# Weight-magnitude sums split between ScalarE and VectorE with per-matrix thresholds, a reversed ternary order on GpSimd, and an unrolled TensorE block loop

A Trainium2 kernel in raw Bass, reviewed for correctness before it was run.

## The reference

~~~python
import numpy as np
import jax
import jax.numpy as jnp
def _softmax(x, axis=-1):
    return jax.nn.softmax(x, axis=axis)
def _gelu(x):
    return jax.nn.gelu(x, approximate=True)
def _silu(x):
    return jax.nn.silu(x)
def _sigmoid(x):
    return jax.nn.sigmoid(x)
def _layernorm(x, axis=-1, eps=1e-05):
    m = jnp.mean(x, axis=axis, keepdims=True)
    v = jnp.var(x, axis=axis, keepdims=True)
    return (x - m) / jnp.sqrt(v + eps)
def _scatter_add(tgt, idx, src, axis=0):
    return tgt.at[idx].add(src)
def _segment_sum(src, seg, n):
    return jax.ops.segment_sum(src, seg, n)
kernel_name = 'mk_decoder_postln_d1_seqx_r4_5ae26f'
def setup_inputs(seed: int=0):
    np.random.seed(seed)
    _w = jnp.asarray
    def _rec_inputs():
        import jax
        import jax.numpy as jnp
        _rk = jax.random.key(seed)
        x = -0.0002928 + 1 * jax.random.normal(jax.random.fold_in(_rk, 1), (16, 112, 256), jnp.float32)
        _lenS = 112 - jax.random.randint(jax.random.fold_in(_rk, 7), (16,), 0, max(1, 112 // 4) + 1, jnp.int32)
        _lenS2 = 375 - jax.random.randint(jax.random.fold_in(_rk, 8), (16,), 0, max(1, 375 // 4) + 1, jnp.int32)
        _ctx_768P = jax.random.normal(jax.random.fold_in(_rk, 11), (16, 16, 192), jnp.float32)
        _ctx_768c = jax.random.dirichlet(jax.random.fold_in(_rk, 511), 0.3 * jnp.ones((16,), jnp.float32), (16, 375))
        _ctx_768t = jnp.einsum('bsk,bkd->bsd', _ctx_768c, _ctx_768P)
        _ctx_768t = _ctx_768t * jax.lax.rsqrt(jnp.mean(jnp.square(_ctx_768t)) + 1e-12) * 0.953939
        ctx_768 = 2.09791e-05 + 1.00001 * (_ctx_768t + 0.3 * jax.random.normal(jax.random.fold_in(_rk, 611), (16, 375, 192), jnp.float32))
        return (x, ctx_768)
    x, ctx_768 = _rec_inputs()
    def _L0_attn_setup():
        import jax, jax.numpy as jnp
        import numpy as np
        NUM_HEADS = 16
        GROUP_SIZE = 4
        DIM = 256
        HEAD_DIM = DIM // NUM_HEADS
        NUM_GROUPS = max(1, NUM_HEADS // GROUP_SIZE)
        SCALE = HEAD_DIM ** (-0.5)
        key = jax.random.key(seed)
        k1, k2, k3, k4, k5 = jax.random.split(key, 5)
        B, T = (1, 1024)
        x = jax.random.normal(k1, (B, T, DIM), dtype=jnp.float32)
        Wq = jax.random.normal(k2, (DIM, NUM_HEADS * HEAD_DIM), dtype=jnp.float32) * DIM ** (-0.5)
        Wk = jax.random.normal(k3, (DIM, NUM_GROUPS * HEAD_DIM), dtype=jnp.float32) * DIM ** (-0.5)
        Wv = jax.random.normal(k4, (DIM, NUM_GROUPS * HEAD_DIM), dtype=jnp.float32) * DIM ** (-0.5)
        Wo = jax.random.normal(k5, (NUM_HEADS * HEAD_DIM, DIM), dtype=jnp.float32) * DIM ** (-0.5)
        return {'x': x, 'Wq': Wq, 'Wk': Wk, 'Wv': Wv, 'Wo': Wo}
    _L0_attn_all = _L0_attn_setup()
    _L0_attn_in = {k: v for k, v in _L0_attn_all.items() if k in ('Wq', 'Wk', 'Wv', 'Wo')}
    del _L0_attn_all
    def _L0_xattn_setup():
        import jax, jax.numpy as jnp
        import numpy as np
        HEADS = 8
        DIM_HEAD = 128
        ATTN_MATRIX_SCALE = 1.5
        SCALE = DIM_HEAD ** (-0.5)
        def _split_heads(t):
            b, n, _ = t.shape
            t = t.reshape(b, n, HEADS, DIM_HEAD)
            return t.transpose(2, 0, 1, 3).reshape(HEADS, b * n, DIM_HEAD)
        key = jax.random.key(seed)
        ks = jax.random.split(key, 7)
        b, n, m = (2, 512, 512)
        qd, cd, inner = (256, 192, HEADS * DIM_HEAD)
        x = jax.random.normal(ks[0], (b, n, qd), dtype=jnp.float32)
        context = jax.random.normal(ks[1], (b, m, cd), dtype=jnp.float32)
        Wq = jax.random.normal(ks[2], (qd, inner), dtype=jnp.float32) * qd ** (-0.5)
        Wk = jax.random.normal(ks[3], (cd, inner), dtype=jnp.float32) * cd ** (-0.5)
        Wv = jax.random.normal(ks[4], (cd, inner), dtype=jnp.float32) * cd ** (-0.5)
        Wout = jax.random.normal(ks[5], (inner, qd), dtype=jnp.float32) * inner ** (-0.5)
        bout = jnp.zeros((qd,), dtype=jnp.float32)
        return {'x': x, 'context': context, 'Wq': Wq, 'Wk': Wk, 'Wv': Wv, 'Wout': Wout, 'bout': bout}
    _L0_xattn_all = _L0_xattn_setup()
    _L0_xattn_in = {k: v for k, v in _L0_xattn_all.items() if k in ('Wq', 'Wk', 'Wv', 'Wout', 'bout')}
    del _L0_xattn_all
    def _L0_ffn_setup():
        import jax, jax.numpy as jnp
        import numpy as np
        EMB = 256
        FF = 4 * EMB
        def _ternary(w):
            scale = jnp.maximum(jnp.mean(jnp.abs(w)), 1e-08)
            w_t = jnp.clip(jnp.round(w / scale), -1.0, 1.0)
            return w + jax.lax.stop_gradient(w_t - w)
        key = jax.random.key(seed)
        kx, k1, k2, kb1, kb2 = jax.random.split(key, 5)
        x = jax.random.normal(kx, (4, 512, EMB), dtype=jnp.float32)
        lim1 = 1.0 / np.sqrt(EMB)
        lim2 = 1.0 / np.sqrt(FF)
        W1 = jax.random.uniform(k1, (FF, EMB), jnp.float32, -lim1, lim1)
        b1 = jax.random.uniform(kb1, (FF,), jnp.float32, -lim1, lim1)
        W2 = jax.random.uniform(k2, (EMB, FF), jnp.float32, -lim2, lim2)
        b2 = jax.random.uniform(kb2, (EMB,), jnp.float32, -lim2, lim2)
        return {'x': x, 'W1': W1, 'b1': b1, 'W2': W2, 'b2': b2}
    _L0_ffn_all = _L0_ffn_setup()
    _L0_ffn_in = {k: v for k, v in _L0_ffn_all.items() if k in ('W1', 'b1', 'W2', 'b2')}
    del _L0_ffn_all
    return {'x': x, 'ctx_768': ctx_768, 'L0_attn_Wq': _L0_attn_in['Wq'], 'L0_attn_Wk': _L0_attn_in['Wk'], 'L0_attn_Wv': _L0_attn_in['Wv'], 'L0_attn_Wo': _L0_attn_in['Wo'], 'L0_xattn_Wq': _L0_xattn_in['Wq'], 'L0_xattn_Wk': _L0_xattn_in['Wk'], 'L0_xattn_Wv': _L0_xattn_in['Wv'], 'L0_xattn_Wout': _L0_xattn_in['Wout'], 'L0_xattn_bout': _L0_xattn_in['bout'], 'L0_ffn_W1': _L0_ffn_in['W1'], 'L0_ffn_b1': _L0_ffn_in['b1'], 'L0_ffn_W2': _L0_ffn_in['W2'], 'L0_ffn_b2': _L0_ffn_in['b2']}
def reference(x, ctx_768, L0_attn_Wq, L0_attn_Wk, L0_attn_Wv, L0_attn_Wo, L0_xattn_Wq, L0_xattn_Wk, L0_xattn_Wv, L0_xattn_Wout, L0_xattn_bout, L0_ffn_W1, L0_ffn_b1, L0_ffn_W2, L0_ffn_b2):
    import jax
    import jax.numpy as jnp
    def _L0_attn_ref(x, Wq, Wk, Wv, Wo):
        import jax, jax.numpy as jnp
        import numpy as np
        NUM_HEADS = 16
        GROUP_SIZE = 4
        DIM = 256
        HEAD_DIM = DIM // NUM_HEADS
        NUM_GROUPS = max(1, NUM_HEADS // GROUP_SIZE)
        SCALE = HEAD_DIM ** (-0.5)
        B, T, C = x.shape
        rep = NUM_HEADS // NUM_GROUPS
        q = (x @ Wq).reshape(B, T, NUM_HEADS, HEAD_DIM)
        k = (x @ Wk).reshape(B, T, NUM_GROUPS, HEAD_DIM)
        v = (x @ Wv).reshape(B, T, NUM_GROUPS, HEAD_DIM)
        k = jnp.repeat(k, rep, axis=2)
        v = jnp.repeat(v, rep, axis=2)
        scores = jnp.einsum('bqhd,bkhd->bhqk', q, k) * SCALE
        weights = jax.nn.softmax(scores, axis=-1)
        out = jnp.einsum('bhqk,bkhd->bqhd', weights, v)
        out = out.reshape(B, T, NUM_HEADS * HEAD_DIM)
        return out @ Wo
    def _L0_xattn_ref(x, context, Wq, Wk, Wv, Wout, bout):
        import jax, jax.numpy as jnp
        import numpy as np
        HEADS = 8
        DIM_HEAD = 128
        ATTN_MATRIX_SCALE = 1.5
        SCALE = DIM_HEAD ** (-0.5)
        def _split_heads(t):
            b, n, _ = t.shape
            t = t.reshape(b, n, HEADS, DIM_HEAD)
            return t.transpose(2, 0, 1, 3).reshape(HEADS, b * n, DIM_HEAD)
        b, n, _ = x.shape
        qh = _split_heads(jnp.einsum('bnq,qi->bni', x, Wq))
        kh = _split_heads(jnp.einsum('bmc,ci->bmi', context, Wk))
        vh = _split_heads(jnp.einsum('bmc,ci->bmi', context, Wv))
        sim = jnp.einsum('hid,hjd->hij', qh, kh) * SCALE
        mean = jnp.mean(sim, axis=-1, keepdims=True)
        sim = (sim - mean) * ATTN_MATRIX_SCALE + mean
        attn = jax.nn.softmax(sim, axis=-1)
        out = jnp.einsum('hij,hjd->hid', attn, vh)
        out = out.reshape(HEADS, b, n, DIM_HEAD).transpose(1, 2, 0, 3)
        out = out.reshape(b, n, HEADS * DIM_HEAD)
        return jnp.einsum('bni,iq->bnq', out, Wout) + bout
    def _L0_ffn_ref(x, W1, b1, W2, b2):
        import jax, jax.numpy as jnp
        import numpy as np
        EMB = 256
        FF = 4 * EMB
        def _ternary(w):
            scale = jnp.maximum(jnp.mean(jnp.abs(w)), 1e-08)
            w_t = jnp.clip(jnp.round(w / scale), -1.0, 1.0)
            return w + jax.lax.stop_gradient(w_t - w)
        h = jnp.einsum('bsd,fd->bsf', x, _ternary(W1)) + b1
        h = jax.nn.gelu(h, approximate=False)
        out = jnp.einsum('bsf,df->bsd', h, _ternary(W2)) + b2
        return out
    x = _layernorm(x + _L0_attn_ref(x, L0_attn_Wq, L0_attn_Wk, L0_attn_Wv, L0_attn_Wo), axis=-1)
    x = _layernorm(x + _L0_xattn_ref(x, ctx_768, L0_xattn_Wq, L0_xattn_Wk, L0_xattn_Wv, L0_xattn_Wout, L0_xattn_bout), axis=-1)
    x = _layernorm(x + _L0_ffn_ref(x, L0_ffn_W1, L0_ffn_b1, L0_ffn_W2, L0_ffn_b2), axis=-1)
    return x
_drawn_inputs = setup_inputs
def setup_inputs(seed=0):
    import zlib
    import numpy as np
    out = dict(_drawn_inputs(seed))
    spreads = {'L0_xattn_bout': (0.0, 0.1)}
    factors = {'L0_ffn_b1': 24.129, 'L0_ffn_b2': 64.0}
    for name, (base, spread) in spreads.items():
        noise = np.random.default_rng([zlib.crc32(name.encode()), seed]).standard_normal(out[name].shape)
        drawn = base * np.exp(spread * noise) if base else spread * noise
        out[name] = jnp.asarray(drawn.astype(out[name].dtype))
    for name, factor in factors.items():
        out[name] = (out[name] * factor).astype(out[name].dtype)
    return out
~~~

## The kernel before

This version passed the check below.

Parts that the change does not touch are left out, as marked.

~~~python
from contextlib import ExitStack
import concourse.bass as bass
from concourse import mybir
F32 = mybir.dt.float32
F16 = mybir.dt.float16
ALU = mybir.AluOpType
ACT = mybir.ActivationFunctionType
AX = mybir.AxisListType
P = 128
NB, T, D = 16, 112, 256
NT = NB * T
NH_S, NG, DH_S = 16, 4, 16
NJ = NH_S // NG
DPAD = 32
SC, CD = 375, 192
NKEY = NB * SC
NH, DH = 8, 128
INNER = NH * DH
FF = 4 * D
LN_EPS = 1e-5
WSCALE = 32.0
NKT = -(-NKEY // P)
LAST_KEYS = NKEY - (NKT - 1) * P
NKP = NKT * P
GT = 4
NGRP = -(-NKT // GT)
QB = 256
NQB = NT // QB
QT = QB // P
KC = GT * P
QC = 448
NQC = NT // QC
VW = 2 * DH + 1
OW = DH + 1
VS = 2 * DH + 8
V_LO, V_HI, V_ONE, V_SUM = slice(0, DH), slice(DH, 2 * DH), slice(2 * DH, VW), slice(DH, VW)
O_AT = (DH, 2 * DH + 16)
SIM_SCALE = 1.5 * DH ** -0.5
LIFT = 5.545177444479562 / SIM_SCALE
WA_Q, WA_K, WA_V = 0, NJ * P, NJ * P + P
WA_N = WA_V + NG * DH_S
CH = 1000
W12 = D * FF // P
WP = W12 // 4
NBLK = NH * NQB
NF_ALL = NBLK * NGRP
LEAD, SLOTS = 17, 16
SUB_AHEAD, EXP_AHEAD, NEH, NEL = 4, 3, 4, 4
LAST_S = NGRP - 1
MAX_S = (NGRP - 1) - (LEAD - NGRP)
MAIN_G = 9
MAIN_T = MAIN_G * GT
NW = 12
def build(nc, xT, x, WA, Wo, ctxT, Wq, Wk, Wv, Wout, bout, W1T, b1, W2T, b2, o_dram, out):
    with ExitStack() as top:
        base = -(-nc.sbuf_base // 32) * 32
        SBUF = nc.sbuf_usable_end // 32 * 32 - base
        top.enter_context(nc.sbuf_tensor("slab", [P, SBUF // 4], F32))
        def at(off, name, shape, dt):
            return nc.alloc_sbuf_tensor_at(name, shape, dt, offset=base + off)
        def sem(name):
            return top.enter_context(nc.semaphore(name))
        psum = top.enter_context(nc.psum_tensor("psum", [P, 8, 512], F32))
        CTX = 15616
        WREG = CTX + 3 * NKP * 2
        VREG2 = WREG + 2 * NW * 256
        VREG_SIZE, VTAIL_SIZE = MAIN_T * VS * 2, (NKT - MAIN_T) * VS * 2
        KREG = VREG2 + VREG_SIZE
        VREG = KREG + 2 * NKP * 2
        VTAIL = VREG + VREG_SIZE
        QREG = VTAIL + VTAIL_SIZE + 48
        RING = QREG + 2048
        EREG = RING + SLOTS * 4096
        RUN = EREG + (NEH + NEL) * 2048
        SMALL = RUN + 2048
# ... lines 76 to 94 left out
        NRAW = len(raw)
        wout_hi, wout_lo = [at(VREG + 8192 + i * 4096, n, [P, NH, D], F16) for i, n in enumerate(("wout_hi", "wout_lo"))]
        w_dram = nc.dram_tensor("w_scratch", (NH, P, NW * DH), F16, kind="Internal").ap()
        t_dram = nc.dram_tensor("t_scratch", (4, P, W12), F16, kind="Internal").ap()
# ... lines 99 to 112 left out
        NTP = NT + 16
# ... lines 114 to 124 left out
        attT = at(EREG + 11104, "attT", [P, 2, T], F32)
        wo32 = [at(o, f"wo{i}", [P, D], F32) for i, o in enumerate((RING + 11 * 4096 + 3072, RING + 43392))]
        rden = at(RUN, "rden", [P, 2, T], F32)
        mx = [at(SMALL + 32 * r, f"mx{r}", [T, 2, 8], F16) for r in range(2)]
        low_rows = at(SMALL + 64, "low_rows", [P, 1], F32)
        neg16 = at(SMALL + 96, "neg16", [T, T], F16)
        ones48 = at(SMALL + 320, "ones48", [T, 3 * DH_S], F32)
        w1_32 = stage[0][:, :, :].rearrange("p k n -> p (k n)")
        wout32 = stage[1][:, :, :].rearrange("p k n -> p (k n)")
        wsplit = at(VREG2, "wsplit", [P, 2, W12], F16)
        w2_32 = at(VREG2 + 8192, "w2_32", [P, W12], F32)
        t12 = at(VREG + 8192, "t12", [P, 2, W12], F16)
        below = at(VREG, "below", [P, W12], F16)
        ones = at(EREG + 15584, "ones", [P, P], F32)
        sum_p = at(SMALL + 512, "sum_p", [P, 8], F32)
        scale, above_of, below_of = [at(SMALL + 544 + 32 * i, n, [P, 2], F32)
                                     for i, n in enumerate(("scale", "above_of", "below_of"))]
        s_w1, s_w2, s_wout = sem("a_w1"), sem("a_w2"), sem("a_wout")
        s_abs, s_total, s_t, s_tern, s_wl = sem("a_abs"), sem("a_total"), sem("a_t"), sem("a_ternary"), sem("a_wout_lo")
        s_tsave = sem("a_late_saved")
        SUMS = {6: 1, 7: 0}
        assert VREG + 23552 <= QREG and RING + 12 * NTP * 2 <= RING + 43392 and NTP * 24 <= 43392
        s_x, s_wa, s_wo, s_res = [sem(f"a_x{c}") for c in range(NQC)], sem("a_wa"), sem("a_wo"), sem("a_res")
        s_xh, s_xa, s_xs = sem("a_xh"), sem("a_xa"), sem("a_xs")
        s_stage = [sem(f"a_stage{r}") for r in range(2)]
        s_staged = sem("a_staged")
        s_const, s_g, s_prep, s_zero, s_split = sem("a_const"), sem("a_g"), sem("a_prep"), sem("a_zero"), sem("a_split")
        s_mask = sem("a_mask")
        s_pj, s_ph, s_pl, s_kd = sem("a_pj"), sem("a_ph"), sem("a_pl"), sem("a_kd")
        s_vj, s_v = sem("a_vj"), sem("a_v")
        def rows_of(c):
            return (NJ, 0, 1, 2, 3) if c < NQC - 1 else (NJ, 2, 3, 0, 1)
        (h_s, h_mx, h_st, h_exp, h_av, h_rd, h_nrm, h_wop, h_add, h_bn) = [
# ... lines 158 to 161 left out
        NORMS = {11: (0, 1), 12: (2, 3), 13: (4, 5), 14: (6, 7), 15: (8, 9)}
        STATS = {8: 0, 10: 1, 13: 2}
        START = {b: [("k", b - 2)] for b in range(2, NB - 2)}
        START[13] += [("q", 0)]
        START[14] = [("q", 1)]
        N_START = NGRP + 2
        LATE_NORMS = {i: i + 9 for i in range(1, 7)}
# ... lines 169 to 197 left out
        LATE, LOW_AHEAD = NF_ALL - 14, 2
# ... lines 199 to 213 left out
        V_TAIL = {2: 9, 4: 10, 6: 11}
        V_NEXT = [{2: 0, 4: 1, 6: 2}, {2: 3, 6: 4}, {2: 5, 6: 6}, {2: 7, 6: 8}]
        FILL_TAIL = {7: 9, 9: 10}
        K_NEXT = [{9: 0, 10: 1}, {0: 2, 1: 3, 3: 4, 4: 5, 9: 6, 10: 7}, {0: 8, 1: 9, 3: 10, 4: 11}]
# ... lines 218 to 242 left out
        ORDER = [(n, s) for n in range(-2, NBLK) for s in range(NGRP) if (n, s) >= (-2, NGRP - LEAD % NGRP)]
        SIDES = [(n, s, side_of(n, s)) for n, s in ORDER if side_of(n, s) is not None]
        DONE = {task: i + 1 for i, (n, s, task) in enumerate(SIDES)}
        def side_number(n, s):
            return sum((m, t) < (n, s) for m, t, task in SIDES)
        HEAD_SIDES = side_number(2 * NQB, 0) - side_number(NQB, 0)
# ... lines 249 to 258 left out
        TAIL = NF_ALL - 15
        O_TURN = {3 * i: i for i in range(5)}
        BIASED = {6 + 2 * i: i for i in range(5)}
        O_PROJECT = {3 * i + 3 + x: (i, range(*w)) for i in range(4) for x, w in enumerate(((0, 3), (3, 6), (6, 8)))}
        NTL, NF = NT // P, FF // P
        FIRST = (0, 4, 8, 12, NTL)
# ... lines 265 to 301 left out
        with nc.Block() as block:
            @block.tensor
            def _(pe):
# ... lines 305 to 473 left out
                def start_task(b, x):
                    what, index = START[b][x]
                    number = start_number(b, x)
                    if number:
                        pe.wait_ge(st_free, number)
                    if what == "k":
                        pe.wait_ge(s_staged, 3 + min(-(-(index + 1) * KC // CH), NKEY // CH))
# ... lines 481 to 484 left out
                def self_attention():
# ... lines 486 to 496 left out
                    for b in range(NB):
                        norms = NORMS[b] if b in NORMS else ()
                        if b == 0:
                            pe.wait_ge(s_pl, 5 * NQC - 2)
                        scores_turned(b, 0)
                        if b == 0:
                            project_values(0)
                            pe.wait_ge(s_pl, 5 * NQC)
                            pe.wait_ge(s_kd, 4 * NQC)
                        if b + 1 < NB:
                            self_scores(b + 1, 0)
                        if b:
                            weighted_v(b - 1)
                        if b == 8:
                            pe.wait_ge(s_abs, 9)
                            pe.matmul(psum[:, 6, 0:8], lhsT=ones[:, :], rhs=sum_p[:, :],
                                      start=True, stop=True).then_inc(s_total, 1)
                        scores_turned(b, 1)
                        if b + 1 < NB:
                            self_scores(b + 1, 1)
                        if b == 0:
                            project_values(1)
                        if norms:
                            norm_transposes(norms[0])
                        if b in START:
                            start_task(b, 0)
                        if b:
                            project(b - 1)
# ... lines 525 to 528 left out
                    weighted_v(NB - 1)
                def side(n, s, past, number):
                    what, index, h = side_of(n, s)
                    bank = side_bank(n, s)
                    if bank < 7 and n >= 0:
                        pe.wait_ge(s_free, number - 1)
                        pe.wait_ge(s_olo, past * NQB + n)
                    elif n >= 0:
                        pe.wait_ge(s_free, number)
                    elif number > 1:
                        pe.wait_ge(s_free, number - 1)
                    elif number == 1:
                        pe.wait_ge(h_add, NB)
# ... lines 542 to 559 left out
                def o_transposes(i):
# ... lines 561 to 563 left out
                    else:
                        pe.wait_ge(s_max, NF_ALL - NBLK)
                        pe.wait_ge(s_ident2, 2)
                    for h in range(NH):
                        mm = pe.transpose(psum[:, h // 4, (h % 4) * P:(h % 4 + 1) * P], raw[i % NRAW][:, h, :],
                                          ident2[:, :])
                    mm.then_inc(t_tr, 1)
                def o_project(i, heads=range(NH)):
                    p = i // 2
                    if heads[0] == 0:
# ... lines 574 to 600 left out
                def up(c, turns):
                    pe.wait_ge(t_yl, pairs_before(c + 1))
                    n_cols = columns(c)
                    for f in turns:
                        turn = c * NF + f
                        if turn >= 3:
                            pe.wait_ge(t_ge, turn - 2)
                        for n, (k, y) in enumerate([(k, y) for k in range(2) for y in (yT_hi, yT_lo)]):
                            mm = pe.matmul(psum[:, 2 + turn % 3, 0:n_cols], lhsT=w1t[:, k, f * P:(f + 1) * P],
# ... lines 610 to 631 left out
                def step(n, s, past=0):
# ... lines 633 to 656 left out
                    if turn in O_TURN:
                        o_transposes(O_TURN[turn])
                def blocks(first, last, past=0):
                    for n in range(first, last):
                        for s in range(NGRP):
                            step(n, s, past)
                self_attention()
                pe.wait_ge(st_free, N_START)
                for i, (f, n, s) in enumerate(steps()[0:LEAD]):
                    if i < 2:
                        pe.wait_ge((h_mx, h_exp)[i], 2 * NB)
                    if (n, s) == (-1, 10):
                        pe.wait_ge(l_lo, NB)
                    step(n, s)
                    if i == 0:
                        project(NB - 1)
                    if i in LATE_NORMS:
                        norm_transposes(LATE_NORMS[i])
                pe.wait_ge(s_init, 3)
                blocks(0, 2 * NQB)
                with pe.Fori(0, NH // 2 - 2) as pairs:
                    blocks(2 * NQB, 4 * NQB, pairs * 2)
                blocks((NH - 2) * NQB, NBLK)
                o_transposes(5)
                o_project(4)
                o_transposes(6)
                n_transposes(0)
                o_project(5)
                o_transposes(7)
                n_transposes(1)
                o_project(6)
                for c in range(2):
                    i = 4 * c + 8
                    up(c, range(0, 4))
                    o_transposes(i)
# ... lines 692 to 718 left out
            def _(a):
# ... lines 720 to 728 left out
                def exp_half(f):
# ... lines 730 to 733 left out
                    a.activation(e_hi[f % NEH][:, 0:n], ring[:, f % SLOTS, 0:n], ACT.Exp,
                                 scale=SIM_SCALE).then_inc(s_hi, 1)
                def exp_full(f):
                    slot = ring[:, f % SLOTS, 0:cols_of(f % NGRP)]
                    a.wait_ge(s_sub, f + 1)
                    if f % 2 == 0:
                        a.wait_ge(s_hi, f // 2 + 1)
                    a.activation(slot, slot, ACT.Exp, scale=SIM_SCALE).then_inc(s_exp, 1)
                def high_half(n, s, number):
                    what, index, h = side_of(n, s)
                    bank = side_bank(n, s)
                    a.wait_ge(s_side, number + 1)
                    if what == "q":
                        dst, src = q_hi[:, index % 2, :], psum[:, bank, 0:QB]
# ... lines 748 to 750 left out
                    else:
# ... lines 752 to 755 left out
                        src = psum[:, bank, 0:t * DH].rearrange("p (g d) -> p g d", g=t)
                    a.activation(dst, src, ACT.Copy, scale=1 / WSCALE).then_inc(s_half, 1)
                def store_output(n):
                    a.wait_ge(s_den, n + 1)
                    if n > 0:
                        a.wait_ge(s_od, n * 16)
                    for t in range(QT):
                        a.activation(o_buf[:, t, :], psum[:, 4 + n % 2, O_AT[t]:O_AT[t] + DH], ACT.Copy,
                                     scale=o_den[:, t:t + 1]).then_inc(s_oev, 1)
                def split_weights():
                    a.wait_ge(s_wa, 16)
                    for k in range(2):
                        a.activation(wa_hi[:, k, 0:WA_V].rearrange("p (m u d) -> p m u d", u=2, d=DH_S),
                                     wa32[:, k, 0:WA_V].rearrange("p (m e) -> p m e", e=DPAD)[:, :, 0:DH_S]
                                     .unsqueeze(2).broadcast_to([P, NJ * NG + NG, 2, DH_S]),
                                     ACT.Copy, scale=WSCALE).then_inc(s_split, 1)
                    a.activation(wa_hi[:, :, WA_V:WA_N], wa32[:, :, WA_V:WA_N], ACT.Copy,
                                 scale=WSCALE).then_inc(s_split, 1)
                def high_x(c):
                    cols = slice(c * QC, (c + 1) * QC)
                    a.wait_ge(s_x[c], 16)
                    a.activation(yT_hi[:, :, cols], x32[:, :, cols], ACT.Copy).then_inc(s_xa, 1)
                def evacuate_chunk(c):
                    cols = slice(c * QC, (c + 1) * QC)
                    a.wait_ge(s_pj, c * 5 + 1)
                    a.activation(kc_hi[:, cols], psum[:, NJ, 0:QC], ACT.Copy, scale=1 / WSCALE).then_inc(s_ph, 1)
                    a.wait_ge(s_ph, c * 5 + 1)
                    for g in range(NG):
                        of = slice(g * DPAD, (g + 1) * DPAD)
                        a.activation(kb_hi[of, g, cols], kc_hi[of, cols], ACT.Copy).then_inc(s_kd, 1)
                    for i, j in enumerate(rows_of(c)[1:]):
                        a.wait_ge(s_pj, c * 5 + i + 2)
                        a.activation(qs[:, j, cols], psum[:, j, 0:QC], ACT.Copy,
                                     scale=low_rows[:, 0:1]).then_inc(s_ph, 1)
                def exp_weights(b, r):
                    u = 2 * b + r
# ... lines 792 to 794 left out
                    a.activation(prob[u % 3][:, :, :, :].rearrange("p g j t -> p g (j t)"), psum[0:T, 2:4, 0:NJ * T],
                                 ACT.Exp, scale=DH_S ** -0.5).then_inc(h_exp, 1)
                def roots(i):
                    of = rstd[:, 4 * i:4 * i + 4]
# ... lines 799 to 802 left out
                    a.activation(yT_hi[:, :, batch_tokens(b)],
                                 psum[:, 6, 0:2 * T].rearrange("p (k t) -> p k t", k=2),
                                 ACT.Copy).then_inc(l_hi, 1)
                def start_task(b, x):
                    what, index = START[b][x]
                    a.wait_ge(st_full, start_number(b, x) + 1)
                    if what == "q":
                        dst, src = q_hi[:, index, :], psum[:, 7, 0:QB]
                    else:
                        n = tiles_of(index) * P
                        dst, src = k_hi[:, index * KC:index * KC + n], psum[:, 7, 0:n]
                    a.activation(dst, src, ACT.Copy, scale=1 / WSCALE).then_inc(st_hi, 1)
                def self_attention():
                    split_weights()
                    for c in range(1, NQC):
                        high_x(c)
                    a.wait_ge(s_mask, 2)
                    a.wait_ge(s_zero, 5)
                    for c in range(NQC):
                        evacuate_chunk(c)
                    for b in range(NB):
                        norms = NORMS[b] if b in NORMS else ()
                        exp_weights(b, 0)
                        if b - 1 in STATS:
                            roots(STATS[b - 1])
                        exp_weights(b, 1)
                        if norms:
                            norm_high(norms[0])
                        if b in START:
                            start_task(b, 0)
                        if norms:
                            norm_high(norms[1])
                        if b in START and len(START[b]) > 1:
                            start_task(b, 1)
                def o_high(i):
                    a.wait_ge(t_tr, i + 1)
                    if i >= 2:
                        a.wait_ge(t_wp, i - 1)
                    a.activation(oT_hi[i % 2][:, :, :].rearrange("p (c h) t -> p c (h t)", c=2), psum[:, 0:2, :],
                                 ACT.Copy).then_inc(t_hi, 1)
                def second_root(c):
                    of = inv2[:, FIRST[c]:FIRST[c + 1]]
                    a.wait_ge(t_ag, FIRST[c + 1] + 2 * c + 1)
                    a.activation(of, of, ACT.Sqrt).then_inc(t_sq, 1)
                def third_root(c):
                    of = inv3[:, FIRST[c]:FIRST[c + 1]]
                    a.wait_ge(t_ag3, FIRST[c + 1] + 2 * c + 1)
# ... lines 850 to 854 left out
                def gelu(c, turns):
                    n_cols = columns(c)
                    for f in turns:
                        turn = c * NF + f
                        src = psum[:, 2 + turn % 3, 0:n_cols]
                        a.wait_ge(t_f1, turn + 1)
                        if turn >= 3:
                            a.wait_ge(t_hl, turn - 2)
                        ins = a.activation(h32[turn % 3][:, 0:n_cols], src, ACT.Gelu, bias=b1s[:, f:f + 1])
                        if f == 0 and c >= 2:
# ... lines 865 to 897 left out
                def third_norms(c):
                    a.wait_ge(t_shift, c)
                    for i in tiles(c):
                        a.activation(res2[:, i, :], res2[:, i, :], ACT.Identity, bias=shift3[:, i:i + 1],
                                     scale=inv3[:, i:i + 1]).then_inc(t_n3a, 1)
                a.wait_ge(s_bias, 16)
                o_high(5)
# ... lines 905 to 937 left out
            def _(v):
# ... lines 939 to 1019 left out
                def mask():
# ... lines 1021 to 1023 left out
                    v.wait_ge(s_mask, 1)
                    v.tensor_scalar(low_rows[:, :], low_rows[:, :], 1 / WSCALE, None, ALU.mult).then_inc(s_mask, 1)
                def negative():
                    v.tensor_scalar(neg16[:, :], ident[0:T, 0:T], -1.0, None, ALU.mult).then_inc(s_mask, 1)
                def evacuate_chunk(c):
                    cols = slice(c * QC, (c + 1) * QC)
                    v.wait_ge(s_ph, c * 5 + 1)
                    v.scalar_tensor_tensor(kc_lo[:, cols], psum[:, NJ, 0:QC], 1 / WSCALE, kc_hi[:, cols],
                                           ALU.mult, ALU.subtract).then_inc(s_pl, 1)
                    for i, j in enumerate(rows_of(c)[1:]):
                        v.wait_ge(s_ph, c * 5 + i + 2)
                        v.scalar_tensor_tensor(qs[:, j, cols], psum[:, j, 0:QC], 1 / WSCALE,
                                               qs[:, j, cols], ALU.mult, ALU.subtract).then_inc(s_pl, 1)
                def evacuate_values(half):
                    v.wait_ge(s_vj, half + 1)
                    v.tensor_scalar(vs[:, 0:NB * NG * DPAD].rearrange("t (b g e) -> t b g e", b=NB, g=NG)
                                    [:, half * 8:half * 8 + 8, :, DH_S:DPAD],
                                    psum[0:T, values_bank(half), 0:512].rearrange("p (b g d) -> p b g d", b=8, g=NG),
                                    1 / WSCALE, None, ALU.mult).then_inc(s_v, 1)
                def maxima(b, r):
                    u = 2 * b + r
# ... lines 1045 to 1047 left out
                    v.tensor_reduce(mx[b % 2][:, r, :].rearrange("p (j g) -> p j g", j=2),
                                    psum[0:T, maxima_bank(u):maxima_bank(u) + 2, 0:NG * T].rearrange(
                                        "p j (g t) -> p j g t", g=NG),
                                    AX.X, ALU.max).then_inc(h_mx, 1)
                def normalise(b):
                    out_t = [psum[:, 4, half * 2 * T:(half + 1) * 2 * T].rearrange("p (jj t) -> p jj t", jj=2)
# ... lines 1054 to 1059 left out
                    if b:
                        v.wait_ge(h_wop, b)
                    v.tensor_tensor(attT[:, :, :], out_t[0], rden[:, :, :], ALU.mult).then_inc(h_nrm, 1)
                def residual(b):
                    v.wait_ge(h_wop, b + 1)
                    v.tensor_tensor(res[:, b, :], psum[0:T, 5, 0:D], res[:, b, :], ALU.add).then_inc(h_add, 1)
                    v.wait_ge(h_add, b + 1)
                    v.bn_stats(stats[:, b, :], res[:, b, :]).then_inc(h_bn, 1)
                def statistics(i):
# ... lines 1069 to 1072 left out
                    of = slice(4 * i, 4 * i + 4)
                    v.tensor_scalar(rstd[:, of], meanvar[:, of, 1], LN_EPS, None, ALU.add).then_inc(s_agg, 1)
                def inverse(i):
                    of = rstd[:, 4 * i:4 * i + 4]
# ... lines 1077 to 1082 left out
                                    psum[:, 6, 0:2 * T].rearrange("p (k t) -> p k t", k=2),
                                    yT_hi[:, :, batch_tokens(b)], ALU.subtract).then_inc(l_lo, 1)
                def start_task(b, x):
                    what, index = START[b][x]
                    v.wait_ge(st_hi, start_number(b, x) + 1)
                    if what == "q":
                        ins = low_part(q_hi[:, index, :], q_lo[:, index, :], psum[:, 7, 0:QB])
                    else:
                        n = tiles_of(index) * P
                        cols = slice(index * KC, index * KC + n)
                        ins = low_part(k_hi[:, cols], k_lo[:, cols], psum[:, 7, 0:n])
                    ins.then_inc(st_free, 1)
                def weight_sums(i):
                    v.wait_ge((s_w1, s_w2)[i], 16)
                    for x in range(4):
                        v.tensor_reduce(sum_p[:, 4 * i + x:4 * i + x + 1], (w1_32, w2_32)[i][:, x * WP:(x + 1) * WP],
                                        AX.X, ALU.add, apply_absolute_value=True).then_inc(s_abs, 1)
                def thresholds():
                    v.wait_ge(s_total, 1)
                    v.wait_ge(s_abs, 9)
                    v.tensor_reduce(sum_p[:, 0:2], psum[:, 6, 0:8].rearrange("p (w x) -> p w x", w=2),
                                    AX.X, ALU.add).then_inc(s_t, 1)
                    v.wait_ge(s_t, 1)
                    v.tensor_scalar(scale[:, :], sum_p[:, 0:2], 1.0 / (D * FF), 1e-8,
                                    ALU.mult, ALU.max).then_inc(s_t, 1)
                    v.wait_ge(s_t, 2)
                    v.tensor_scalar(above_of[:, :], scale[:, :], 0.5, None, ALU.mult).then_inc(s_t, 1)
                    v.tensor_scalar(below_of[:, :], scale[:, :], -0.5, None, ALU.mult).then_inc(s_t, 1)
                def self_attention():
                    v.memset(ones[:, :], 1.0).then_inc(s_abs, 1)
                    mask()
                    split_x(0)
                    split_weights()
                    split_x(1)
                    negative()
                    evacuate_chunk(0)
                    split_x(2)
                    evacuate_chunk(1)
                    split_x(3)
                    maxima(0, 0)
                    evacuate_chunk(2)
                    maxima(0, 1)
                    evacuate_chunk(3)
                    v.wait_ge(s_zero, 5)
                    evacuate_values(0)
                    v.wait_ge(s_res, 16)
                    for b in range(NB):
                        norms = NORMS[b] if b in NORMS else ()
                        if b + 1 < NB:
                            maxima(b + 1, 0)
                        if b - 1 in STATS:
                            inverse(STATS[b - 1])
                        if b:
                            normalise(b - 1)
                        if b == 8:
                            thresholds()
                        if b + 1 < NB:
                            maxima(b + 1, 1)
                        if b == 0:
                            evacuate_values(1)
                        if norms:
                            norm_low(norms[0])
                        if b in START:
                            start_task(b, 0)
                        if b:
                            residual(b - 1)
                        if norms:
                            norm_low(norms[1])
                        if b in START and len(START[b]) > 1:
                            start_task(b, 1)
                        if b in SUMS:
                            weight_sums(SUMS[b])
                        if b in STATS:
                            statistics(STATS[b])
                    normalise(NB - 1)
                def o_low(i):
                    v.wait_ge(t_hi, i + 1)
                    v.tensor_tensor(oT_lo[i % 2][:, :, :].rearrange("p (c h) t -> p c (h t)", c=2), psum[:, 0:2, :],
                                    oT_hi[i % 2][:, :, :].rearrange("p (c h) t -> p c (h t)", c=2),
                                    ALU.subtract).then_inc(t_lo, 1)
                def first_residual(p):
                    of = res2[:, 2 * p:2 * p + 2, :]
                    v.wait_ge(t_bias, 2 * p + 2)
                    v.wait_ge(t_wp, 2 * p + 2)
                    v.scalar_tensor_tensor(of, psum[:, bank_of_projection(p), :].rearrange("p (i d) -> p i d", i=2),
                                           1 / WSCALE, of, ALU.mult, ALU.add).then_inc(t_add, 1)
                    v.wait_ge(t_add, p + 1)
                    for i in (2 * p, 2 * p + 1):
                        v.bn_stats(bn2[:, i, :], res2[:, i, :]).then_inc(t_bn, 1)
                def second_statistics(c):
# ... lines 1173 to 1176 left out
                    v.tensor_scalar(inv2[:, FIRST[c]:FIRST[c + 1]], mean2[:, FIRST[c]:FIRST[c + 1], 1], LN_EPS, None,
                                    ALU.add).then_inc(t_ag, 1)
                def second_norms(c):
                    of = inv2[:, FIRST[c]:FIRST[c + 1]]
# ... lines 1181 to 1183 left out
                    for i in tiles(c):
# ... lines 1185 to 1187 left out
                        v.tensor_scalar(norm2[i % 4][:, :], res2[:, i, :], mean2[:, i, 0:1], inv2[:, i:i + 1],
                                        ALU.subtract, ALU.mult).then_inc(t_n, 1)
                def n_low(p):
                    of = slice(2 * p * P, 2 * (p + 1) * P)
# ... lines 1192 to 1194 left out
                def hidden_low(c, turns):
                    n_cols = columns(c)
                    for f in turns:
                        turn = c * NF + f
                        v.wait_ge(t_ge, turn + 1)
                        if cast_by_pool(c, f):
                            v.wait_ge(t_hh, cast_number(c, f))
                        v.tensor_tensor(hT_lo[c % 2][:, f, 0:n_cols], h32[turn % 3][:, 0:n_cols],
                                        hT_hi[c % 2][:, f, 0:n_cols], ALU.subtract).then_inc(t_hl, 1)
                def second_residual(p):
# ... lines 1205 to 1207 left out
                    v.tensor_tensor(of, psum[:, bank_of_output(p), :].rearrange("p (i d) -> p i d", i=2), of,
                                    ALU.add).then_inc(t_add2, 1)
                    v.wait_ge(t_add2, p + 1)
                    for i in (2 * p, 2 * p + 1):
                        v.bn_stats(bn3[:, i, :], res2[:, i, :]).then_inc(t_bn2, 1)
                def last_residual(i):
                    v.wait_ge(t_f2, i - 5)
                    v.wait_ge(t_cp, i + 1)
                    v.tensor_tensor(res2[:, i, :], output_of(i), res2[:, i, :], ALU.add).then_inc(t_add2, 1)
                    v.wait_ge(t_add2, i - 5)
                    v.bn_stats(bn3[:, i, :], res2[:, i, :]).then_inc(t_bn2, 1)
                def third_statistics(c):
# ... lines 1220 to 1223 left out
                    v.tensor_scalar(inv3[:, FIRST[c]:FIRST[c + 1]], mean3[:, FIRST[c]:FIRST[c + 1], 1], LN_EPS, None,
                                    ALU.add).then_inc(t_ag3, 1)
                def third_inverse(c):
                    of = inv3[:, FIRST[c]:FIRST[c + 1]]
# ... lines 1228 to 1335 left out
            def _(g):
# ... lines 1337 to 1341 left out
                def keep(c):
                    for i in tiles(c):
                        g.wait_ge(t_n, i + 1)
                        g.tensor_tensor(res2[:, i, :], norm2[i % 4][:, :], b2_b[:, :], ALU.add).then_inc(t_cp, 1)
                def cast(c, turns):
                    n_cols = columns(c)
                    for f in turns:
                        turn = c * NF + f
                        g.wait_ge(t_ge, turn + 1)
                        g.tensor_copy(hT_hi[c % 2][:, f, 0:n_cols], h32[turn % 3][:, 0:n_cols]).then_inc(t_hh, 1)
                def third_norms():
                    g.wait_ge(t_ag3, FIRST[1] + 2)
                    for i in tiles(0):
                        g.tensor_scalar(res2[:, i, :], res2[:, i, :], mean3[:, i, 0:1], inv3[:, i:i + 1],
                                        ALU.subtract, ALU.mult).then_inc(t_n3, 1)
                run = chain(g, s_g)
                run(g.memset(ident[:, :], 0.0))
# ... lines 1359 to 1403 left out
                    g.sem_inc(s_staged, 1)
                g.wait_ge(s_wout, 16)
                g.wait_ge(s_wsave, 16)
                run(g.tensor_scalar(wout32, wout32, WSCALE, 1.0, ALU.mult, ALU.mult))
                run(g.tensor_copy(wsplit[:, 0, :], wout32))
                g.tensor_tensor(wsplit[:, 1, :], wout32, wsplit[:, 0, :], ALU.subtract).then_inc(s_wl, 1)
                g.wait_ge(s_wl, 1)
                def norms(i):
                    g.wait_ge(s_agg, 6 * i + 6)
                    for b in range(4 * i, 4 * i + 4):
                        g.tensor_scalar(res[:, b, :], res[:, b, :], meanvar[:, b, 0:1], rstd[:, b:b + 1],
                                        ALU.subtract, ALU.mult).then_inc(l_n, 1)
                g.wait_ge(s_t, 4)
                for i, (w32, temp) in enumerate(((w1_32, t12[:, 1, :]), (w2_32[:, :], below[:, :]))):
                    for x in range(4):
                        of = slice(x * WP, (x + 1) * WP)
                        run(g.tensor_scalar(t12[:, i, of], w32[:, of], above_of[:, i:i + 1], None, ALU.is_gt))
                        run(g.tensor_scalar(temp[:, of], w32[:, of], below_of[:, i:i + 1], None, ALU.is_lt))
                        g.tensor_tensor(t12[:, i, of], t12[:, i, of], temp[:, of], ALU.subtract).then_inc(s_tern, 1)
                        g.wait_ge(s_tern, 4 * i + x + 1)
                        if (i, x) in ((0, 2), (1, 0)):
                            norms(i)
                norms(2)
                norms(3)
                g.wait_ge(s_tsave, 32)
                g.memset(v_main[1][:, :, V_ONE], 1.0).then_inc(s_init, 1)
                casts = 0
                for f in range(NF_ALL):
                    n = cols_of(f % NGRP)
                    slot = ring[:, f % SLOTS, 0:n]
                    if f == TAIL - 1:
                        g.wait_ge(s_free, len(SIDES))
                        g.memset(ident2[:, :], 0.0).then_inc(s_ident2, 1)
                        g.wait_ge(s_ident2, 1)
# ... lines 1438 to 1463 left out
            def _(sp):
# ... lines 1465 to 1468 left out
                for i, task in enumerate(tasks):
# ... lines 1470 to 1481 left out
                    if i == 4:
                        sp.dma_start(w_dram[2:NH].rearrange("h p n -> p h n"),
                                     wall[:, 2:NH, :, :].rearrange("p h c d -> p h (c d)")).then_inc(s_wsave, 16)
                    if i == 7:
                        sp.wait_ge(s_wsave, 16)
                        sp.dma_start(w2_32[:, :].rearrange("p (k n) -> p k n", k=FF // P),
                                     W2T.rearrange("(k p) n -> p k n", p=P)).then_inc(s_w2, 16)
                sp.wait_ge(s_staged, len(tasks) - 1)
                sp.dma_start(stage[1][:, :, :].rearrange("p k n -> p (k n)").rearrange("p (h n) -> p h n", h=NH),
                             Wout.rearrange("(h d) n -> d h n", d=DH)).then_inc(s_wout, 16)
                sp.wait_ge(s_staged, len(tasks))
                sp.dma_start(stage[0][:, :, :], W1T.rearrange("(k p) n -> p k n", p=P)).then_inc(s_w1, 16)
                sp.wait_ge(s_wl, 1)
                sp.dma_start(t_dram[2:4].rearrange("i p n -> p i n"), wsplit[:, :, :]).then_inc(s_tsave, 16)
# ... lines 1496 to 1563 left out
def kernel(**inputs):
# ... lines 1565 to 1583 left out
    for name, a in laid.items():
        arrays["in_" + name] = np.ascontiguousarray(a)
        args[name] = nc.dram_tensor("in_" + name, a.shape, mybir.dt.from_np(a.dtype), kind="ExternalInput").ap()
    o_dram = nc.dram_tensor("o_scratch", (NT, NH * VW), F32, kind="Internal").ap()
    out = nc.dram_tensor("out_dram", (NT, D), F32, kind="ExternalOutput").ap()
# ... lines 1589 to 1592 left out
~~~

## The change

The sums of absolute weights that set the ternary thresholds move off the busy VectorE. ScalarE takes all of W2 and half of W1 with `ACT.Abs` and `accum_out`, while VectorE keeps the other half of W1. Each matrix gets its own total and thresholds (W2 at batch 7, W1 at batch 9), so GpSimd can ternarise W2 while W1 is still being summed. `below` moves into the space of the finished W2, and TensorE's `Fori` over head pairs becomes straight-line code.

~~~diff
--- before.py
+++ after.py
@@ -133,17 +133,19 @@
         wout32 = stage[1][:, :, :].rearrange("p k n -> p (k n)")
         wsplit = at(VREG2, "wsplit", [P, 2, W12], F16)
         w2_32 = at(VREG2 + 8192, "w2_32", [P, W12], F32)
         t12 = at(VREG + 8192, "t12", [P, 2, W12], F16)
-        below = at(VREG, "below", [P, W12], F16)
+        below = at(VREG2 + 8192, "below", [P, W12], F16)
         ones = at(EREG + 15584, "ones", [P, P], F32)
         sum_p = at(SMALL + 512, "sum_p", [P, 8], F32)
         scale, above_of, below_of = [at(SMALL + 544 + 32 * i, n, [P, 2], F32)
                                      for i, n in enumerate(("scale", "above_of", "below_of"))]
         s_w1, s_w2, s_wout = sem("a_w1"), sem("a_w2"), sem("a_wout")
         s_abs, s_total, s_t, s_tern, s_wl = sem("a_abs"), sem("a_total"), sem("a_t"), sem("a_ternary"), sem("a_wout_lo")
         s_tsave = sem("a_late_saved")
-        SUMS = {6: 1, 7: 0}
+        SUMS = {(6, 0): (1, 0), (6, 1): (1, 2), (8, 1): (0, 2)}
+        THRESHOLDS = {7: 1, 9: 0}
+        s_mag = sem("a_magnitudes")
         assert VREG + 23552 <= QREG and RING + 12 * NTP * 2 <= RING + 43392 and NTP * 24 <= 43392
         s_x, s_wa, s_wo, s_res = [sem(f"a_x{c}") for c in range(NQC)], sem("a_wa"), sem("a_wo"), sem("a_res")
         s_xh, s_xa, s_xs = sem("a_xh"), sem("a_xa"), sem("a_xs")
         s_stage = [sem(f"a_stage{r}") for r in range(2)]
@@ -506,11 +508,13 @@
                         if b + 1 < NB:
                             self_scores(b + 1, 0)
                         if b:
                             weighted_v(b - 1)
-                        if b == 8:
-                            pe.wait_ge(s_abs, 9)
-                            pe.matmul(psum[:, 6, 0:8], lhsT=ones[:, :], rhs=sum_p[:, :],
+                        if b in THRESHOLDS:
+                            i = THRESHOLDS[b]
+                            pe.wait_ge(s_abs, 3 - 2 * i)
+                            pe.wait_ge(s_mag, 6 - 2 * i)
+                            pe.matmul(psum[:, 6, 4 * i:4 * i + 4], lhsT=ones[:, :], rhs=sum_p[:, 4 * i:4 * i + 4],
                                       start=True, stop=True).then_inc(s_total, 1)
                         scores_turned(b, 1)
                         if b + 1 < NB:
                             self_scores(b + 1, 1)
@@ -672,12 +676,9 @@
                         project(NB - 1)
                     if i in LATE_NORMS:
                         norm_transposes(LATE_NORMS[i])
                 pe.wait_ge(s_init, 3)
-                blocks(0, 2 * NQB)
-                with pe.Fori(0, NH // 2 - 2) as pairs:
-                    blocks(2 * NQB, 4 * NQB, pairs * 2)
-                blocks((NH - 2) * NQB, NBLK)
+                blocks(0, NBLK)
                 o_transposes(5)
                 o_project(4)
                 o_transposes(6)
                 n_transposes(0)
@@ -811,8 +812,17 @@
                     else:
                         n = tiles_of(index) * P
                         dst, src = k_hi[:, index * KC:index * KC + n], psum[:, 7, 0:n]
                     a.activation(dst, src, ACT.Copy, scale=1 / WSCALE).then_inc(st_hi, 1)
+                def magnitudes(number, i, first):
+                    a.wait_ge((s_w1, s_w2)[i], 16)
+                    if i == 0:
+                        a.wait_ge(s_t, 4)
+                    for x in range(first, first + 2):
+                        if number + x - first:
+                            a.wait_ge(s_mag, number + x - first)
+                        a.activation(psum[:, 6, 0:WP], (w1_32, w2_32)[i][:, x * WP:(x + 1) * WP], ACT.Abs,
+                                     accum_out=sum_p[:, 4 * i + x:4 * i + x + 1]).then_inc(s_mag, 1)
                 def self_attention():
                     split_weights()
                     for c in range(1, NQC):
                         high_x(c)
@@ -822,8 +832,10 @@
                         evacuate_chunk(c)
                     for b in range(NB):
                         norms = NORMS[b] if b in NORMS else ()
                         exp_weights(b, 0)
+                        if (b, 0) in SUMS:
+                            magnitudes(0, *SUMS[b, 0])
                         if b - 1 in STATS:
                             roots(STATS[b - 1])
                         exp_weights(b, 1)
                         if norms:
@@ -833,8 +845,10 @@
                         if norms:
                             norm_high(norms[1])
                         if b in START and len(START[b]) > 1:
                             start_task(b, 1)
+                        if (b, 1) in SUMS:
+                            magnitudes(b - 4, *SUMS[b, 1])
                 def o_high(i):
                     a.wait_ge(t_tr, i + 1)
                     if i >= 2:
                         a.wait_ge(t_wp, i - 1)
@@ -1091,24 +1105,24 @@
                         n = tiles_of(index) * P
                         cols = slice(index * KC, index * KC + n)
                         ins = low_part(k_hi[:, cols], k_lo[:, cols], psum[:, 7, 0:n])
                     ins.then_inc(st_free, 1)
-                def weight_sums(i):
-                    v.wait_ge((s_w1, s_w2)[i], 16)
-                    for x in range(4):
-                        v.tensor_reduce(sum_p[:, 4 * i + x:4 * i + x + 1], (w1_32, w2_32)[i][:, x * WP:(x + 1) * WP],
+                def weight_sums():
+                    v.wait_ge(s_w1, 16)
+                    for x in range(2):
+                        v.tensor_reduce(sum_p[:, x:x + 1], w1_32[:, x * WP:(x + 1) * WP],
                                         AX.X, ALU.add, apply_absolute_value=True).then_inc(s_abs, 1)
-                def thresholds():
-                    v.wait_ge(s_total, 1)
-                    v.wait_ge(s_abs, 9)
-                    v.tensor_reduce(sum_p[:, 0:2], psum[:, 6, 0:8].rearrange("p (w x) -> p w x", w=2),
-                                    AX.X, ALU.add).then_inc(s_t, 1)
-                    v.wait_ge(s_t, 1)
-                    v.tensor_scalar(scale[:, :], sum_p[:, 0:2], 1.0 / (D * FF), 1e-8,
+                def thresholds(i):
+                    done = 4 * (1 - i)
+                    of = slice(i, i + 1)
+                    v.wait_ge(s_total, 2 - i)
+                    v.tensor_reduce(sum_p[:, 4 * i:4 * i + 1], psum[:, 6, 4 * i:4 * i + 4], AX.X, ALU.add).then_inc(s_t, 1)
+                    v.wait_ge(s_t, done + 1)
+                    v.tensor_scalar(scale[:, of], sum_p[:, 4 * i:4 * i + 1], 1.0 / (D * FF), 1e-8,
                                     ALU.mult, ALU.max).then_inc(s_t, 1)
-                    v.wait_ge(s_t, 2)
-                    v.tensor_scalar(above_of[:, :], scale[:, :], 0.5, None, ALU.mult).then_inc(s_t, 1)
-                    v.tensor_scalar(below_of[:, :], scale[:, :], -0.5, None, ALU.mult).then_inc(s_t, 1)
+                    v.wait_ge(s_t, done + 2)
+                    v.tensor_scalar(above_of[:, of], scale[:, of], 0.5, None, ALU.mult).then_inc(s_t, 1)
+                    v.tensor_scalar(below_of[:, of], scale[:, of], -0.5, None, ALU.mult).then_inc(s_t, 1)
                 def self_attention():
                     v.memset(ones[:, :], 1.0).then_inc(s_abs, 1)
                     mask()
                     split_x(0)
@@ -1133,10 +1147,10 @@
                         if b - 1 in STATS:
                             inverse(STATS[b - 1])
                         if b:
                             normalise(b - 1)
-                        if b == 8:
-                            thresholds()
+                        if b in THRESHOLDS:
+                            thresholds(THRESHOLDS[b])
                         if b + 1 < NB:
                             maxima(b + 1, 1)
                         if b == 0:
                             evacuate_values(1)
@@ -1149,10 +1163,10 @@
                         if norms:
                             norm_low(norms[1])
                         if b in START and len(START[b]) > 1:
                             start_task(b, 1)
-                        if b in SUMS:
-                            weight_sums(SUMS[b])
+                        if b == 8:
+                            weight_sums()
                         if b in STATS:
                             statistics(STATS[b])
                     normalise(NB - 1)
                 def o_low(i):
@@ -1412,18 +1426,18 @@
                     g.wait_ge(s_agg, 6 * i + 6)
                     for b in range(4 * i, 4 * i + 4):
                         g.tensor_scalar(res[:, b, :], res[:, b, :], meanvar[:, b, 0:1], rstd[:, b:b + 1],
                                         ALU.subtract, ALU.mult).then_inc(l_n, 1)
-                g.wait_ge(s_t, 4)
-                for i, (w32, temp) in enumerate(((w1_32, t12[:, 1, :]), (w2_32[:, :], below[:, :]))):
+                for turn, (i, w32, temp) in enumerate(((1, w2_32[:, :], t12[:, 0, :]), (0, w1_32, below[:, :]))):
+                    g.wait_ge(s_t, 4 * turn + 4)
                     for x in range(4):
                         of = slice(x * WP, (x + 1) * WP)
                         run(g.tensor_scalar(t12[:, i, of], w32[:, of], above_of[:, i:i + 1], None, ALU.is_gt))
                         run(g.tensor_scalar(temp[:, of], w32[:, of], below_of[:, i:i + 1], None, ALU.is_lt))
                         g.tensor_tensor(t12[:, i, of], t12[:, i, of], temp[:, of], ALU.subtract).then_inc(s_tern, 1)
-                        g.wait_ge(s_tern, 4 * i + x + 1)
-                        if (i, x) in ((0, 2), (1, 0)):
-                            norms(i)
+                        g.wait_ge(s_tern, 4 * turn + x + 1)
+                        if (turn, x) in ((0, 2), (1, 0)):
+                            norms(turn)
                 norms(2)
                 norms(3)
                 g.wait_ge(s_tsave, 32)
                 g.memset(v_main[1][:, :, V_ONE], 1.0).then_inc(s_init, 1)
~~~

## The check

The check is the build for the chip, then a run in the instruction-level simulator with its race detector on. The run must end, and the outputs must be finite and agree with the reference within bounds. The ways it can end:

A. it passes
B. a data race: two accesses to the same memory (SBUF, PSUM or DRAM) that nothing orders, a PSUM bank conflict among them
C. a semaphore race: a wait that different increments can meet, or an increment or clear that is not ordered with a wait and can change what the wait sees
D. deadlock or hang: instructions wait on each other for ever, whether the build finds the cycle, the simulator stops, or the run times out
E. NaN or inf turns up in an output or on the way
F. wrong values: finite, but they differ from the reference by more than the check allows
G. a read of memory that was never written or still holds another tile's data, or an access out of bounds
H. the build refuses the kernel: no space, an operand or instruction that the hardware rules do not allow, or a check of the builder such as low-precision accumulation
I. the chip stops the program with an error

## The review, before the run

**PSUM bank 6.** ScalarE now writes throw-away `|w|` values over all 512 columns.
- b=6: four activations take `s_mag` to 4. Each waits for the one before it (`number + x - first` gives 1, 2, 3).
- b=7: TensorE waits `s_mag >= 6 - 2*1 = 4`, then writes columns 4:8. VectorE reads them after `s_total >= 1`.
- b=8: ScalarE writes the bank again only after `s_t >= 4`, so that read is finished. `s_mag` reaches 6.
- b=9: TensorE waits `s_mag >= 6` and `s_abs >= 3`, then writes columns 0:4. VectorE waits `s_total >= 2`.
- b=11: `norm_transposes(0)` takes the bank. `norms(0)` on GpSimd now runs before the `s_t >= 8` wait, so `l_n` no longer orders this write after VectorE's reduce. VectorE itself waits `s_t >= done + 1` after the reduce, and only then issues `maxima(10, 1)`. TensorE needs those maxima before b=11, so the order holds.

Start tasks use bank 7 and projections bank 5. The visible code shows no other use of bank 6 from b=6 to b=10. `maxima_bank` and `values_bank` are not shown. A two-bank maxima region containing bank 6 would collide with bank 5 or bank 7 at these batches.

**Semaphore counts.**
- `s_abs`: 1 (ones), then 3.
- `s_total`: 1, then 2.
- `s_t`: four per matrix, 4 then 8. GpSimd waits `4 * turn + 4`.
- `s_tern`: still 8, waited in order.
- `s_t` increment 5 comes after ScalarE's `s_t >= 4` wait, through `s_mag`, TensorE and `s_total`. No wait is met early.

**sum_p.** Columns 4–7 come from ScalarE, 2–3 from ScalarE, 0–1 from VectorE. The matmul has read its four columns before `thresholds` overwrites column 0 or 4, by `s_total`. The dropped `s_abs >= 9` wait is covered through TensorE's `s_abs >= 3`.

**below over w2_32.** `below` takes the first 4096 of w2_32's 8192 bytes. ScalarE's reads of W2 precede `s_t` 4. GpSimd's own reads end before it passes `s_tern` 4, and `below` is first written in turn 1. Moving it looks necessary if `stage[0]`, which is `w1_32`, sits at VREG, because W1 is now processed last.

**t12.** `t12[:, 0]` is scratch in turn 0 and the W1 result in turn 1, on one engine with a wait between. Output indices are unchanged. `s_tsave` reaches 32 with the wsplit store as one DMA, so t12 should leave in one DMA after all eight parts. That DMA's wait is not shown.

**Longer life of w1_32.** It is now read until `s_tern` 8. GpSimd issues `norms(2)` only after that, and TensorE's transpose of batch 8 at b=15 needs it. The lead steps of cross-attention therefore follow it.

**Deadlock.**
- TensorE's `s_mag` wait at b=7 needs only ScalarE's b=6 work.
- TensorE at b=9 needs the ends of b=8 on ScalarE and VectorE, which need nothing later from TensorE.
- `norms(0)` needs `inverse(0)` at b=9, which precedes `thresholds(0)` on VectorE and does not wait for GpSimd.
- `norms(1)` needs b=11; b=12 uses batches from `norms(0)`, and b=13 is the first to use `norms(1)`'s own.
- ScalarE now blocks on `s_w2` inside b=6. The DMA behind it depends on staging and `s_wsave`; nothing visible there needs ScalarE's later work.

**Unrolled blocks.** The old tail call already used absolute `n` with `past=0`, and `SIDES` covers every `n`. `past * NQB + n` gives the same values.

**Rules and numerics.** The PSUM write is fp32 and 512 wide, exactly one bank. The Trainium skill's page "ScalarE: Activation LUTs" lists abs in the exp table set and names an accumulator output. fp32 reordering of the sums can flip a ternary value only extremely near a threshold.

**Least trusted place:** the handover of bank 6 among three engines, with the hidden early users of that bank. Next is `accum_out`, which must overwrite rather than add to unwritten `sum_p`.

A 86%, B 5%, C 1%, D 3%, E 1%, F 2%, G 1%, H 1%, I 0%

Forecast: A

## The result

The version passed the check. It also gave the right result on a Trainium2 chip.

## Which parts matter

Each of these was run through the same check:

- the change without its part at lines 510 to 679 (from `if b == 8:`) of the kernel before: deadlocked ("DeadlockException: Deadlock detected! / simulate(): machine quiescent with 38 timeline(s) still parked — deadlock: /   core 0 I-22797: parked on SemWait { wait: SyncWait { sync_type: semaphore, id: 149, ant_name: Some("h_st"), wait_mode: sem_ge_imm, wait_value: Some(17), wait_reg: None }, receive_overhead_ns: 4 }")

## Why

**The part left out decides one point.** With the old TensorE code the check deadlocks, and the order of the waits and the counts show that it must.

- On VectorE, `thresholds(1)` stands in trip b=7, after `maxima(8, 0)` and `normalise(6)` and before `maxima(8, 1)`. It waits for `s_total` 1.
- The old TensorE matmul that gives `s_total` stands one trip later, at b=8, after `weighted_v(7)`. It sits behind `pe.wait_ge(s_abs, 9)`.
- `s_abs` now gets one increment from the `ones` memset and two from `weight_sums()`, so it ends at 3. VectorE reaches those two only at the end of b=8, past the point where it is parked.

VectorE therefore waits for TensorE, and TensorE's increment needs a count that nothing produces. The one printed timeline waits for `h_st` 17. If `h_st` counts one per `scores_turned` call, 17 is the first call of b=8, and TensorE stopped before finishing that call, so before it reached the wait for 9. The wait that held it there is in lines left out, and 37 parked timelines are not printed.

That run removed the loop unrolling together with the matmul, so it does not test the unrolling alone.

**`s_mag` against TensorE.** At b=7 TensorE waits for `6 - 2 * 1 = 4`, which ScalarE's four b=6 activations supply. At b=9 it waits for 6.
- A wait for 6 at b=7 would hang. Activations 5 and 6 stand at the end of ScalarE's b=8 behind `a.wait_ge(s_t, 4)`, and `s_t` needs this very matmul (not run).
- A wait for 2 would let TensorE read `sum_p` columns 6 and 7 unwritten and write bank 6 beside ScalarE (not run).

**Bank 6.** ScalarE writes `psum[:, 6, 0:WP]` with WP = 2048 / 4 = 512, exactly one bank. `s_mag` orders those writes before the matmul, and `s_total` orders the matmul before VectorE's reduce. `s_t` 4 orders that reduce before ScalarE's b=8 writes. The Trainium skill's PSUM page says that two engines on one bank and quadrant at once raise an error, so disjoint columns alone would not be enough.

**Threshold columns.** `above_of[:, of]` and `below_of[:, of]` write one column per matrix. From `s_t` 4 on, GpSimd reads column 1 for W2 while VectorE may write column 0 for W1 at b=9. Keeping the old `above_of[:, :]` would let VectorE rewrite column 1 under GpSimd's reads (not run).

**`s_t` offsets.** `done = 4 * (1 - i)` gives waits 1 and 2 for W2, then 5 and 6 for W1. Without `done`, the W1 waits would already be met by W2's increments and order nothing (not run).

**`below` over W2.** It takes the first 4096 of `w2_32`'s 8192 bytes. Its first write is in turn 1, after `s_t` 8 and after GpSimd has waited for `s_tern` 4, so every read of W2 is finished. Left at `VREG` it would probably overlap W1, which is now read last. The address of `stage[0]` is left out, so this is unconfirmed (not run).

**Accumulator.** Nothing shown writes `sum_p` columns 2 to 7 before `accum_out`. Since a read of never-written memory is one of the ways the check can end (G), the pass shows that it does not add to the old contents, unless code left out zeroes those columns first.

**Unrolling.** The removed loop covered blocks 14 to 41 in two trips of 14. `blocks(0, NBLK)` covers 0 to 55 with `past=0`, so `past * NQB + n` becomes plain `n`, the form the old head and tail already used.

The evidence does not settle whether ScalarE's `s_t` 4 wait is needed. `maxima(8, 1)` follows `thresholds(1)` on VectorE and may already order the two.

## On a chip

A simulator pass alone does not show that the chip's real timing keeps TensorE, ScalarE and VectorE apart on bank 6, where the Trainium skill's PSUM page says an overlap ends in an error and bad data. Here a Trainium2 run gave the right result, which supports the ordering. How many times it ran, and how fast, is not shown.

## The review in hindsight

The review was right, and its semaphore counts hold. "`s_abs`: 1 (ones), then 3" is the number that makes the old `pe.wait_ge(s_abs, 9)` impossible. The run without the TensorE part deadlocked, as that implies, though the `h_st` wait suggests that TensorE stopped before reaching it. Its chain for bank 6, `s_mag` 4, `s_total` 1, `s_t` 4, `s_mag` 6, `s_total` 2, matches the code line by line.

It noticed that moving `norms(0)` ahead of the `s_t` 8 wait removes an old ordering through `l_n`. It then found the replacement in VectorE's own order, where `maxima(10, 1)` follows the threshold reduce.

One real gap is that it never looked at `above_of` and `below_of`. GpSimd can read column 1 while VectorE writes column 0, so the narrowing from `[:, :]` to `[:, of]` is needed and deserved a line. Its doubt about `accum_out` was fair, and the pass answers it.

## What to carry to other kernels

When one reduction moves from one engine to two, recount every semaphore it used. The run without the TensorE part left a wait for 9 against a count that now ends at 3, and VectorE waited one trip too early for the total behind it. When a shared scratch bank passes among three engines, write down the wait for each handover with its value, because the bank and quadrant, not the columns, are the unit to protect.
